# A change to a kernel

A Trainium2 kernel in raw Bass. Each change is traced through the code before it is run; then its result is given, and at the end why.

## The inputs

From the reference program:

~~~python
kernel_name = 'mk_metaformer_d2_conv_nchw96_d6ddd1'
~~~

The reference program's inputs, by name, type and shape:

~~~text
x: float32 [32, 96, 56, 56]
L0_conv_w_exp: float32 [576, 96]
L0_conv_g1: float32 [576]
L0_conv_b1: float32 [576]
L0_conv_m1: float32 [576]
L0_conv_v1: float32 [576]
L0_conv_w_dw: float32 [576, 1, 3, 3]
L0_conv_g2: float32 [576]
L0_conv_b2: float32 [576]
L0_conv_m2: float32 [576]
L0_conv_v2: float32 [576]
L0_conv_w_se1: float32 [24, 576]
L0_conv_b_se1: float32 [24]
L0_conv_w_se2: float32 [576, 24]
L0_conv_b_se2: float32 [576]
L0_conv_w_proj: float32 [96, 576]
L0_conv_g3: float32 [96]
L0_conv_b3: float32 [96]
L0_conv_m3: float32 [96]
L0_conv_v3: float32 [96]
L0_ffn_W1: float32 [384, 96]
L0_ffn_b1: float32 [384]
L0_ffn_W2: float32 [96, 384]
L0_ffn_b2: float32 [96]
L1_conv_w1: float32 [96, 96]
L1_conv_b1: float32 [96]
L1_conv_w21: float32 [96, 96]
L1_conv_b21: float32 [96]
L1_conv_w22: float32 [96, 96]
L1_conv_b22: float32 [96]
L1_conv_w3: float32 [96, 96]
L1_conv_b3: float32 [96]
L1_conv_gn1_w: float32 [96]
L1_conv_gn1_b: float32 [96]
L1_conv_gn2_w: float32 [96]
L1_conv_gn2_b: float32 [96]
L1_ffn_W1: float32 [384, 96]
L1_ffn_b1: float32 [384]
L1_ffn_W2: float32 [96, 384]
L1_ffn_b2: float32 [96]
~~~

## The kernel

This version passes the check below. Parts that the changes do not touch are left out, as marked.

~~~python
import concourse.bass as bass
from concourse import mybir
fp32, fp16, fp8, i32 = mybir.dt.float32, mybir.dt.float16, mybir.dt.float8e5, mybir.dt.int32
ALU = mybir.AluOpType
ACT = mybir.ActivationFunctionType
NIMG, C, HH, WW = 32, 96, 56, 56
NPOS = HH * WW
ROWS = 7
NT = HH // ROWS
TW = ROWS * WW
MID, SEH = 576, 24
NCH = MID // 128
CW = MID - NCH * 128
NCK = NCH + 1
PW = WW + 2
TAPS = 9
HALF = HH // 2
NT4 = HALF // ROWS
HID, NHC = 4 * C, 4 * C // 128
# ... lines 20 to 28 left out
RING = 3
def weave(*lists):
    at = [((n + 0.5) / len(x), j, s) for j, x in enumerate(lists) for n, s in enumerate(x)]
    return [s for _, _, s in sorted(at, key=lambda a: a[:2])]
def lagged(first, second, lag):
    out = []
    for t in range(NT + lag):
        if t < NT:
            out += first(t)
        if t >= lag:
# ... lines 39 to 133 stand in the diff
    WEXP = sb("w_exp", [C, MID], fp32)
    BN = sb("bn", [128, 8, NCK], fp32)
    SCB = sb("bn_affine", [128, 4, NCK], fp32)
    WDW = sb("w_dw", [128, NCK, TAPS], fp32)
    BSE2 = sb("b_se2", [128, NCK], fp32)
    WP = sb("w_proj", [128, NCK, C], fp32)
    WPS = sb("w_proj_gated", [128, NCK, C], fp32)
    SE1 = sb("w_se1", [128, NCK, SEH], fp32)
# ... lines 142 to 144 left out
    B3 = sb("bn3_bias", [C, 1], fp32)
    DG = sb("w_dw_diag", [128, TAPS, 128], fp32)
    CEN = sb("centering", [C, C], fp32)
# ... lines 148 to 150 left out
    VL1 = sb("v_l1", [C, 8], fp32)
    W3S = sb("w3_scaled", [C, C], fp32)
    W1Q = sb("w1_q", [C, 2, HID], fp8)
# ... lines 154 to 160 stand in the diff
    Y = {th: sb(f"rstd_{th}", [VR, VW], fp32) for th in "ab"}
    TMP = {th: sb(f"newton_{th}", [VR, VW], fp32) for th in "ab"}
    ST = sb("bn_stats", [C, NT, 6], fp32)
    GN = sb("gn_small", [C, 12], fp32)
    AG_M, AG_V, MU, DV, EV, GV, GY, GT, GA, GC, GM, B3C = range(12)
    banks = [nc.alloc_psum_tensor(f"bank{n}", [128, 512], fp32) for n in range(4)]
    ring, small = banks[:RING], banks[3]
    PB = nc.alloc_psum_tensor("b_banks", [128, 4, 512], fp32)
    VPS = {"a": small[0:C, 0:VW], "b": small[0:C, 128:128 + VW]}
    SEP1, SEP2 = small[0:SEH, 256:257], small[:, 260:260 + NCK]
    GNP = PB[0:C, 3, 400:404]
    names = """weights_loaded late_loaded constants_ready setup_dve setup_pool
# ... lines 173 to 178 left out
        combos_done gelus_done pair_added gelus_added w3_scaled conv3_done conv3_added""".split()
    sem = {n: nc.alloc_semaphore(n) for n in names}
# ... lines 181 to 183 left out
    stored = [nc.alloc_semaphore(f"stored{t}") for t in range(NT)]
    N_EXP = NCH * NT + NT4 + 1
# ... lines 186 to 192 stand in the diff
        return max(count, 0) if isinstance(count, int) else count
    def settle(eng, i):
        if not isinstance(i, int):
            eng.sem_inc(sem["settled"], 1)
    def tile(buf, t, p=C):
        return buf[0:p, t * TW:(t + 1) * TW]
    def mid_rows(n, r, rows, lo=0, hi=128, c=1):
        return Hm[n][lo:hi, :].rearrange("p (h w) -> p h w", w=PW)[:, r:r + rows, c:c + WW]
    def g_rows(r, rows):
        a = (r + 1) * GP + 1
        return G[:, a:a + rows * GP].rearrange("p (h w) -> p h w", w=GP)[:, :, 0:WW]
    def rows(ap):
        return ap.rearrange("p (h w) -> p h w", w=WW)
    def wait_bank(pe, prev, m):
        if prev is None:
            return
        (name, *a), back = prev
# ... lines 210 to 215 stand in the diff
        elif name == "expand4":
            pe.wait_ge(sem["activated1"], at(N_ACT1 * i + ACT0[NCH] + a[0] + 1))
        elif name == "halo4":
            pe.wait_ge(sem["activated1"], at(N_ACT1 * i + ACT0[NCH] + NT4 + 2))
        elif name == "dw4":
            pe.wait_ge(sem["activated2_4"], at(NT4 * i + a[0] + 1))
        elif name == "proj":
            pe.wait_ge(sem["layer0_done"], at(NT * i + a[0] + 1))
    def gpsimd_newton(y, v, tmp, s, base):
        n = 0
        for _ in range(3):
# ... lines 227 to 240 left out
    def vector_seed(y, v, s, base):
        nc.vector.wait_ge(sem[s], at(base + 1))
        nc.vector.tensor_scalar(y.bitcast(i32), v.bitcast(i32), 1, None, ALU.logical_shift_right)\
            .then_inc(sem[s], 1)
# ... lines 245 to 252 stand in the diff
            dram = var_dram_a if th == "a" else var_dram_b
            sp.dma_start(dram.rearrange("(r c) -> r c", c=VW), Y[th][:, :])\
                .then_inc(sem[f"rstd_stored_{th}"], 16)
            sp.wait_ge(sem[f"rstd_stored_{th}"], at(16 * count))
            settle(sp, i)
        def rstd_in(th, t, q, norm_before):
            buf = (RA if th == "a" else RB)[t % 2]
            sp.wait_ge(sem[f"normed_{th}"], at(norm_before))
            dram = var_dram_a if th == "a" else var_dram_b
            sp.dma_start(buf[:, :], dram[t * TW:(t + 1) * TW].partition_broadcast(C))\
# ... lines 263 to 270 stand in the diff
                rstd_out("a", NEWT * (n + 1), n + 1, None)
                sp.wait_ge(sem["layer0_done"], at(NT * a))
                settle(sp, i)
            elif name == "norm_a":
# ... lines 275 to 284 stand in the diff
                sp.wait_ge(sem["normed_b"], at(NT * q))
                rstd_out("b", NEWT * (q + 1), q + 1, None)
            elif name == "norm":
                L, t = arg
                rstd_in("b", t, None, NT * (3 * b + L) + t - 1)
            elif name == "shift":
                t = arg[0]
                sp.wait_ge(sem["gelu1_done"], at(NT // 2 * b + min((ROWS * t + ROWS) // (2 * ROWS) + 1, NT // 2)))
# ... lines 293 to 307 left out
            elif name == "proj":
                t = arg[0]
                if t == 0:
                    sp.wait_ge(sem["s_stored"], at(16 * NT * (a + 1)))
# ... lines 312 to 318 left out
            elif name == "add" and arg[0] == 1:
                t = arg[1]
# ... lines 321 to 327 stand in the diff
    def load_s(sp, a, t):
# ... lines 329 to 336 stand in the diff
            for j in range(VT):
                r = VT * t + j
# ... lines 339 to 344 stand in the diff
                if t == 0:
                    pe.wait_ge(sem["x_loaded"], at(16 * (n + 1)))
                wait_bank(pe, prev, i)
                mm(ring[bank][0:C, 0:TW], CEN[:, :], tile(XA, t), start=True, stop=True)\
                    .then_inc(sem["centered_a"], 1)
            elif name == "var_a":
                t = arg[0]
                if t == 0:
                    pe.wait_ge(sem["seed_a"], at(3 * n))
                    pe.wait_ge(sem["seed_b"], at(9 * b + 4))
                pe.wait_ge(sem["squared_a"], at(NT * n + t + 1))
                var_rows("a", t, SQA[t % 2])
            elif name == "expand":
# ... lines 358 to 361 left out
                wait_bank(pe, prev, i)
                mm(ring[bank][:, 0:TW], WEXP[:, 128 * k:128 * k + 128], tile(XCA, t), start=True, stop=True)\
                    .then_inc(sem["expanded"], 1)
            elif name == "expand4":
                t = arg[0]
                wait_bank(pe, prev, i)
                for h in range(2):
                    last = mm(ring[bank][CW * h:CW * h + CW, 0:TW], WEXP[:, 128 * NCH:MID],
                              tile(XCA, NT4 * h + t), start=True, stop=True)
                last.then_inc(sem["expanded"], 1)
            elif name == "halo4":
                wait_bank(pe, prev, i)
                for h, r in enumerate((HALF, HALF - 1)):
                    last = mm(ring[bank][CW * h:CW * h + CW, 0:WW], WEXP[:, 128 * NCH:MID],
                              XCA[:, r * WW:(r + 1) * WW], start=True, stop=True)
                last.then_inc(sem["expanded"], 1)
            elif name == "dw4":
                t = arg[0]
# ... lines 380 to 399 stand in the diff
                for k in range(NCK):
                    last = mm(SEP2[:, k:k + 1], SE2[:, 128 * k:128 * k + 128], S1[:, :], start=True, stop=True)
                last.then_inc(sem["se_matmul"], 1)
            elif name == "proj":
# ... lines 404 to 406 left out
                wait_bank(pe, prev, i)
                o = ring[bank][0:C, 0:TW]
                for k in range(NCH):
                    mm(o, WPS[:, k, :], tile(ACC[k], t, 128), start=(k == 0), stop=False)
                h = t // NT4
                mm(o, WPS[CW * h:CW * h + CW, NCH, :],
                   ACC4[CW * h:CW * h + CW, (t % NT4) * TW:(t % NT4 + 1) * TW], start=False, stop=True)\
                    .then_inc(sem["projected"], 1)
# ... lines 415 to 444 stand in the diff
                pe.wait_ge(sem["up_evacuated"], at(NT * (2 * b + f) + t))
                pe.wait_ge(sem["normed_b"], at(NT * (3 * b + 2 * f) + t + 1))
                settle(pe, i)
                for c in range(NHC):
                    last = mm(PB[:, c, 0:TW], W1Q[:, f, 128 * c:128 * c + 128], tile(XN8, t),
                              start=True, stop=True)
                last.then_inc(sem["up_done"], 1)
            elif name == "down":
                f, t = arg
                pe.wait_ge(sem["down_evacuated"], at(NT * (2 * b + f) + t))
                pe.wait_ge(sem["quantised"], at(NT * (2 * b + f) + t + 1))
                settle(pe, i)
                for c in range(NHC):
                    last = mm(PB[0:C, 3, 0:TW], W2Q[:, f, c, :], Q8[t % 2][:, c, :],
                              start=(c == 0), stop=(c == NHC - 1))
                last.then_inc(sem["down_done"], 1)
# ... lines 461 to 467 stand in the diff
            elif name == "gn":
                q = 2 * b + arg[0]
                for n_, col in ((1, AG_M), (4, EV)):
                    pe.wait_ge(sem["gn_vector"], at(GN_V * q + n_))
                    mm(GNP[:, n_ // 4:n_ // 4 + 1], MEAN[:, :], GN[:, col:col + 1], start=True, stop=True)\
                        .then_inc(sem["gn_matmul"], 1)
            elif name == "gn_weights":
# ... lines 475 to 477 left out
            elif name == "combo":
                t = arg[0]
                pe.wait_ge(shifted[t % 2], at(16 * N_SHIFT * (NT // 2 * b + t // 2 + 1)))
                for p in range(2):
# ... lines 482 to 485 left out
                    for v in range(2):
                        last = mm(rows(PB[0:C, 2 * p + v, 0:TW]), WL1[:, 1 + p, :],
                                  SH[t % 2][:, 2 * p + v, :].rearrange("p (h w) -> p h w", w=GP)[:, :, 0:WW],
                                  start=True, stop=True)
                    last.then_inc(sem["combos_done"], 1)
            elif name == "conv3":
                t = arg[0]
# ... lines 493 to 503 stand in the diff
            f(xc, src, ACT.Copy)
            f(sq, src, ACT.Square).then_inc(sem[s], 1)
        for (name, *arg), bank, _ in steps:
            if name == "center_a":
# ... lines 508 to 512 left out
                act.wait_ge(sem["centered_a"], at(NT * n + t + 1))
                center_out(ring[bank][0:C, 0:TW], tile(XCA, t), SQA[t % 2][:, :], "squared_a")
# ... lines 515 to 534 stand in the diff
            elif name == "halo4":
                act.wait_ge(sem["expanded"], at(N_EXP * a + MM0[NCH] + NT4 + 1))
                for h, r in enumerate((2 + HALF, 1)):
                    lo, hi = CW * h, CW * h + CW
                    f(mid_rows(0, r, 1, lo, hi), rows(ring[bank][lo:hi, 0:WW]), ACT.Silu,
# ... lines 540 to 559 stand in the diff
                f(S1[:, :], SEP1, ACT.Silu, scale=1.0 / NPOS, bias=BSE1[:, :]).then_inc(sem["se_scalar"], 1)
            elif name == "se3":
                act.wait_ge(sem["se_vector"], at(3 * a + 1))
# ... lines 563 to 572 stand in the diff
                act.wait_ge(sem["quantised"], at(q - 1))
                act.wait_ge(sem["up_done"], at(q + 1))
                f(Y16[t % 2][:, :, :], PB[:, 0:NHC, 0:TW], ACT.Copy).then_inc(sem["up_evacuated"], 1)
# ... lines 576 to 583 left out
            elif name == "down":
# ... lines 585 to 588 left out
                f(Y2[t % 2][:, :], PB[0:C, 3, 0:TW], ACT.Copy).then_inc(sem["down_evacuated"], 1)
# ... lines 590 to 596 left out
            elif name == "gelu1":
# ... lines 598 to 600 left out
                r = g_rows(2 * ROWS * u, 2 * ROWS)
                f(r, r, ACT.Gelu, scale=GN[:, GA:GA + 1], bias=GN[:, GC:GC + 1]).then_inc(sem["gelu1_done"], 1)
# ... lines 603 to 614 stand in the diff
            dve.wait_ge(sem[f"rstd_{th}"], at(NEWT * q))
            dve.wait_ge(sem[f"rstd_stored_{th}"], at(16 * q))
            s = f"seed_{th}"
            v.tensor_scalar(V[th][:, :], VPS[th][0:VR, :], 1.0 / C, eps, ALU.mult, ALU.add).then_inc(sem[s], 1)
            vector_seed(Y[th][:, :], V[th][:, :], s, 3 * q)
        for (name, *arg), bank, _ in steps:
            if name == "rstd_a":
                seed("a", n, EPS_LNC)
            elif name == "norm_a":
                t = arg[0]
                dve.wait_ge(rstd_loaded["a"][t % 2], at(16 * (NT // 2 * n + t // 2 + 1)))
# ... lines 626 to 646 stand in the diff
            elif name == "se2":
                dve.wait_ge(sem["se_matmul"], at(2 * a + 2))
                v.tensor_tensor(GATE[:, 0, :], SEP2, BSE2[:, :], ALU.add).then_inc(sem["se_vector"], 1)
            elif name == "se3":
                dve.wait_ge(sem["se_scalar"], at(2 * a + 2))
                v.tensor_scalar(GATE[:, 2, :], GATE[:, 1, :], 0.5, 0.5, ALU.mult, ALU.add)\
                    .then_inc(sem["se_vector"], 1)
                dve.wait_ge(sem["se_vector"], at(3 * a + 2))
                dve.wait_ge(sem["projected"], at(NT * a))
                v.tensor_tensor(WPS[:, :, :], WP[:, :, :],
                                GATE[:, 2, :].unsqueeze(2).to_broadcast([128, NCK, C]), ALU.mult)\
# ... lines 658 to 667 stand in the diff
                seed("b", 3 * b + arg[0], EPS_B[arg[0]])
            elif name == "norm":
                L, t = arg
                if L == 1:
                    dve.wait_ge(rstd_loaded["b"][t % 2], at(16 * (NT // 2 * (3 * b + L) + t // 2 + 1)))
                    v.tensor_tensor(tile(XCB, t), tile(XCB, t), RB[t % 2][:, :], ALU.mult)\
                        .then_inc(sem["normed_b"], 1)
                else:
                    dve.wait_ge(sem["up_done"], at(NT * (2 * b + L // 2)))
                    dve.wait_ge(rstd_loaded["b"][t % 2], at(16 * (NT // 2 * (3 * b + L) + t // 2 + 1)))
                    settle(dve, i)
                    v.tensor_tensor(tile(XN8, t), tile(XCB, t), RB[t % 2][:, :], ALU.mult, saturate=False)\
                        .then_inc(sem["normed_b"], 1)
            elif name == "quant":
                g, t = arg
                q = NT * (2 * b + g) + t
                dve.wait_ge(sem["up_evacuated"], at(q + 1))
                for c in range(NHC):
                    last = v.tensor_scalar(Y16[t % 2][:, c, :], Y16[t % 2][:, c, :], B1Q[:, g, c:c + 1], 0.0,
                                           ALU.add, ALU.max)
                last.then_inc(sem["biased"], 1)
            elif name == "add":
                g, t = arg
                q = NT * (2 * b + g) + t
                dve.wait_ge(sem["down_evacuated"], at(q + 1))
# ... lines 693 to 697 left out
            elif name == "conv1":
                t = arg[0]
                dve.wait_ge(sem["conv1_evacuated"], at(NT * b + t + 1))
                v.bn_stats(ST[:, t, :], g_rows(ROWS * t, ROWS)).then_inc(sem["stats_done"], 1)
            elif name == "gn":
# ... lines 703 to 713 left out
                v.bn_aggr(GN[:, AG_M:AG_V + 1], ST[:, :, :]).then_inc(sem["gn_vector"], 1)
# ... lines 715 to 718 left out
                v.scalar_tensor_tensor(out=col(EV), in0=col(DV), scalar=col(DV), in1=col(AG_V),
                                       op0=ALU.mult, op1=ALU.add).then_inc(sem["gn_vector"], 1)
# ... lines 721 to 724 left out
            elif name == "gn_weights":
                dve.wait_ge(sem["gn_pool"], at(GN_P * (2 * b + 2)))
                v.tensor_scalar(W3S[:, :], WL1[:, 3, :], GN[:, GA:GA + 1], None, ALU.mult)\
                    .then_inc(sem["w3_scaled"], 1)
                dve.wait_ge(sem["gn_matmul"], at(5 * (b + 1)))
                v.tensor_tensor(GN[:, B3C:B3C + 1], GNP[:, 2:3], VL1[:, 3:4], ALU.add)\
# ... lines 731 to 749 stand in the diff
                th, q = ("a", n) if name == "rstd_a" else ("b", 3 * b + arg[0])
                pool.wait_ge(sem[f"seed_{th}"], at(3 * (q + 1)))
                gpsimd_newton(Y[th][:, :], V[th][:, :], TMP[th][:, :], f"rstd_{th}", NEWT * q)
            elif name == "norm_a":
                t = arg[0]
                pool.wait_ge(sem["normed_a"], at(NT * n + t + 1))
                g.tensor_tensor(tile(XA, t), tile(XA, t), tile(XCA, t), ALU.add).then_inc(sem["xplus_a"], 1)
            elif name == "gn":
                q = 2 * b + arg[0]
                base = GN_P * q
                if arg[0]:
                    pool.wait_ge(sem["gelu1_done"], at(NT // 2 * (b + 1)))
                else:
                    pool.wait_ge(sem["w3_scaled"], at(2 * b))
                pool.wait_ge(sem["gn_vector"], at(GN_V * (q + 1)))
                def col(c):
                    return GN[:, c:c + 1]
                gpsimd_newton(col(GY), col(GV), col(GT), "gn_pool", base)
                pool.wait_ge(sem["gn_pool"], at(base + NEWT))
                gain = VL1[:, 4 + 2 * arg[0]:5 + 2 * arg[0]]
                offset = VL1[:, 5 + 2 * arg[0]:6 + 2 * arg[0]]
                g.tensor_tensor(col(GA), col(GY), gain, ALU.mult).then_inc(sem["gn_pool"], 1)
                pool.wait_ge(sem["gn_pool"], at(base + NEWT + 1))
                g.tensor_tensor(col(GT), col(GA), col(MU), ALU.mult).then_inc(sem["gn_pool"], 1)
                pool.wait_ge(sem["gn_pool"], at(base + NEWT + 2))
                g.tensor_tensor(col(GC), offset, col(GT), ALU.subtract).then_inc(sem["gn_pool"], 1)
# ... lines 776 to 788 stand in the diff
             (SE2[:, :], w["w_se2"]), (BSE1[:, :], w["b_se1"]), (BN3[:, :], w["bn3"]),
             (bn3_rows, w["bn3_gv"].partition_broadcast(128)), (WL1[:, :, :], w["w_l1"]),
             (VL1[:, :], w["v_l1"]), (w1_raw, w["w1"]), (w2_raw, w["w2"]), (b1_raw, w["b1"]),
             (b2_raw, w["b2"])]
    n_pool_setup = 9
    rv, ry, rt = (ACC[2][:, 256 * n:256 * n + 2 * NCK + 1 + C] for n in range(3))
    q8_tmp = Q8[0][:, 0, 0:2 * NHC]
    q8_tmp2 = Q8[1][0:C, 0, 0:2]
    def setup_vector(dve):
# ... lines 798 to 811 left out
        for _ in range(3):
# ... lines 813 to 835 left out
        then(v.tensor_copy(q8_tmp2, b2_raw, saturate=False))
        v.tensor_copy(B2Q[:, :], q8_tmp2).then_inc(sem["constants_ready"], 1)
        dve.wait_ge(sem["constants_ready"], 1)
    def setup_gpsimd(pool):
        g = nc.gpsimd
        g.memset(CEN[:, :], -1.0 / C).then_inc(sem["setup_pool"], 1)
# ... lines 842 to 851 left out
        g.memset(Hm[1][:, :], 0.0).then_inc(sem["setup_pool"], 1)
# ... lines 853 to 878 stand in the diff
            for dst, src in loads:
                sp.dma_start(dst, src).then_inc(sem["weights_loaded"], 16)
            run(sp, sync_steps)
            for t in range(NT):
                sp.wait_ge(stored[t], 16 * NIMG)
        @block.gpsimd
        def _(pool):
            setup_gpsimd(pool)
            pool.wait_ge(sem["constants_ready"], 1)
            run(pool, gpsimd_steps)
        @block.vector
        def _(dve):
# ... lines 891 to 894 left out
        def _(act):
            act.wait_ge(sem["constants_ready"], 1)
# ... lines 897 to 899 left out
        def _(pe):
            pe.wait_ge(sem["constants_ready"], 1)
            pe.wait_ge(sem["late_loaded"], 1)
            run(pe, tensor_steps)
def kernel(**inputs):
# ... lines 905 to 908 left out
    def chunks(v):
        full = v[:NCH * 128].reshape(NCH, 128, *v.shape[1:])
        last = np.concatenate([v[NCH * 128:]] * 2)[None]
# ... lines 912 to 938 left out
    var_a = nc.dram_tensor("rstd_row_a", (NPOS,), fp32).ap()
# ... lines 940 to 943 left out
~~~

## The check

Each version is built for the chip and then run in the instruction-level simulator with its race detector on. The run must end, and the outputs must be finite and agree with the reference within bounds. A version can fail by a data race, a semaphore race, a deadlock, NaN or inf, wrong values, a read of memory that it has not written, or a refusal by the build. The simulator fills memory that was never written with NaN and refuses most reads of bytes that still belong to an earlier tile.

## Change 1, to the kernel above

~~~diff
--- before.py
+++ after.py
@@ -39,95 +39,103 @@
             out += second(t - lag)
     return out
 def schedule(do_a, do_b, do_next):
-    dw = [[("dw", k, j) for j in range(TAPS)] if do_a else [] for k in range(NCH)]
-    silu2 = [[("silu2", k)] if do_a else [] for k in range(NCH)]
+    def halves(k):
+        return [("dw", k, h, j) for h in range(2) for j in range(TAPS)] if do_a else []
+    dw0, dw1, dw2, dw3 = (halves(k) for k in range(NCH))
+    dw0 = dw0[TAPS:]
+    next_dw = [("dw", 0, 0, j) for j in range(TAPS)] if do_next else []
+    silu2 = [[("silu2", k, h) for h in range(2)] if do_a else [] for k in range(NCH)]
     expand = [[("expand", k, t) for t in range(NT)] if do_a else [] for k in range(NCH)]
     expand4 = [("pad4",)] + [("expand4", t) for t in range(NT4)] + [("halo4",)] if do_a else []
-    dw4 = [("dw4", t) for t in range(NT4)] if do_a else []
+    dw4 = [s for t in range(NT4) for s in (("dw4", t), ("dw4_more", t, 3), ("dw4_more", t, 6))] if do_a else []
     se = [("se1",), ("se2",), ("se3",)] if do_a else []
-    proj = [("proj", t) for t in range(NT)] if do_a else []
-    def ln(n):
-        return lagged(lambda t: [("center", n, t)], lambda t: [("var", n, t)], 1) + [("rstd", n)]
-    def norm(n):
-        return [("norm", n, t) for t in range(NT)]
     def ffn(f):
         n = 2 * f
+        lags = 3 if f else 5
         return [[("norm", n, t), ("up", f, t)] * (t < NT) + [("quant", f, t - 1)] * (1 <= t <= NT)
-                + [("down", f, t - 2)] * (2 <= t <= NT + 1) + [("add", f, t - 3)] * (t >= 3)
-                for t in range(NT + 3)]
+                + [("down", f, t - 2)] * (2 <= t <= NT + 1) + [("add", f, t - 3)] * (3 <= t <= NT + 2)
+                + ([("center", 1, t - 4)] * (4 <= t <= NT + 3) + [("var", 1, t - 5)] * (t >= 5)) * (f == 0)
+                for t in range(NT + lags)]
     b = do_b
-    next_ln = lagged(lambda t: [("center_a", t)], lambda t: [("var_a", t)], 1) + [("rstd_a",)] if do_next else []
+    next_ln = lagged(lambda t: [("center_a", t)], lambda t: [("var_a", t)], 1) if do_next else []
     next_expand = lagged(lambda t: [("norm_a", t)], lambda t: [("expand", 0, t)], 1) if do_next else []
-    f0 = sum(ffn(0), []) if b else []
+    f0 = ffn(0) if b else [[]] * (NT + 5)
     f1 = ffn(1) if b else [[]] * (NT + 3)
-    conv1 = lagged(lambda t: [("norm", 1, t)], lambda t: [("conv1", t)], 1) if b else []
+    conv1 = lagged(lambda t: [("norm", 1, t)], lambda t: [("conv1", t)], 1)
     combos = [("gelu1", 0)] + [s for t in range(NT) for s in
                                ([("gelu1", t // 2 + 1)] if t % 2 == 0 and t // 2 + 1 < NT // 2 else [])
                                + [("shift", t)] + ([("combo", t - 1)] if t else [])
-                               + ([("sum", t - 2)] if t > 1 else [])] \
-        + [("combo", NT - 1), ("sum", NT - 2), ("sum", NT - 1)]
-    combos = combos if b else []
+                               + ([("sum", t - 3)] if t > 2 else [])] \
+        + [("combo", NT - 1), ("sum", NT - 3), ("sum", NT - 2), ("sum", NT - 1)]
     ln2 = []
     for t in range(NT + 2):
         ln2 += [("conv3", t)] * (t < NT) + [("center", 2, t - 1)] * (1 <= t <= NT) + [("var", 2, t - 2)] * (t > 1)
-    ln2 = ln2 + [("rstd", 2)] if b else []
-    def if_b(x):
-        return x if b else []
-    out = [("load_x",)] if do_next else []
-    out += weave(dw[0][:4], if_b(ln(0)))
-    out += weave(expand[1], dw[0][4:6])
-    out += weave(dw[0][6:], f0[:10])
-    out += silu2[0]
-    out += weave(expand4, dw[1][:1], f0[10:18])
-    out += weave(dw4[:3], dw[1][1:4], f0[18:])
-    out += weave(dw[1][4:7], if_b(ln(1)))
-    out += weave(dw4[3:] + expand[2], dw[1][7:])
-    out += silu2[1]
-    out += weave(dw[2][:3], conv1)
-    out += if_b([("gn", 0)])
-    out += weave(expand[3], dw[2][3:5])
-    out += weave(dw[2][5:], combos)
-    out += if_b([("gn", 1)])
-    out += silu2[2]
-    out += weave(next_ln, dw[3][:3])
-    out += if_b([("gn_weights",)])
-    out += weave(ln2, dw[3][3:6])
-    out += weave(next_expand, dw[3][6:])
-    out += silu2[3] + f1[0] + f1[1] + se
-    for t in range(2, NT + PROJ_LAG):
-        out += f1[t] if t < NT + 3 else []
-        out += proj[t - PROJ_LAG:t - PROJ_LAG + 1] if t >= PROJ_LAG else []
-    return out
-PROJ_LAG = 4
-USES_RING = ("center_a", "expand", "expand4", "halo4", "dw4", "proj")
+    def if_b(*x):
+        return list(x) if b else []
+    def flat(groups):
+        return sum(groups, [])
+    out = if_b(("rstd", 0))
+    out += weave(expand[1], dw0[:6]) + silu2[0][:1]
+    out += weave(flat(f0[:2]), dw0[6:])
+    out += silu2[0][1:] + ([("load_x",)] if do_next else [])
+    out += weave(flat(f0[2:6]), expand4, dw1[:5])
+    out += weave(flat(f0[6:]), dw1[5:12], dw4[:7])
+    out += if_b(("rstd", 1))
+    out += weave(dw1[12:16], dw4[7:])
+    out += weave(conv1 if b else [], dw1[16:], expand[2])
+    out += if_b(("gn", 0))
+    out += weave(expand[3], dw2[:4])
+    out += weave(combos if b else [], dw2[4:17], next_ln)
+    out += if_b(("gn", 1))
+    out += [("rstd_a",)] if do_next else []
+    out += silu2[1] + dw2[17:] + silu2[2][:1] + dw3[:2]
+    out += if_b(("gn_weights",))
+    out += weave(ln2 if b else [], dw3[2:8])
+    out += if_b(("rstd", 2))
+    out += silu2[2][1:] + weave(dw3[8:], next_expand)
+    out += silu2[3] + f1[0] + se[:1] + f1[1] + se[1:]
+    tail = []
+    for t in range(NT + 2):
+        tail += [("proj", t)] * (t < NT) + [("center", 0, t - 1)] * (1 <= t <= NT) + [("var", 0, t - 2)] * (t > 1)
+    out += weave(tail if do_a else [], flat(f1[2:]))
+    return out[:-12] + weave(out[-12:], next_dw)
+USES_RING = ("center_a", "center", "expand", "expand4", "halo4", "dw4", "proj")
 def with_ring(steps, before):
     users = list(before)
     out = []
     for s in steps:
         if s[0] in USES_RING:
-            prev = users[-RING] if len(users) >= RING else None
-            out.append((s, len(users) % RING, prev))
-            users.append((s, 0))
+            prev = users[-RING][:2] if len(users) >= RING else None
+            bank = (users[-1][2] + 1) % RING if users else 0
+            out.append((s, bank, prev))
+            users.append((s, 0, bank))
+        elif s[0] == "dw4_more":
+            held = [u for u in users[-RING:] if u[0] == ("dw4", s[1])]
+            out.append((s, held[0][2], None))
         else:
             out.append((s, None, None))
-    return out, [(s, 1) for s, _ in users]
+    return out, [(s, 1, bank) for s, _, bank in users[-RING:]]
 def program(nc, x, w, out, s_dram, var_dram_a, var_dram_b):
     sb = nc.alloc_sbuf_tensor
-    XA = sb("x_a", [C, NPOS], fp32)
+    X = [sb(f"x{n}", [C, NPOS], fp32) for n in range(2)]
     XCA = sb("xc_a", [C, NPOS], fp32)
     Hm = [sb(f"mid{n}", [128, PW * PW], fp32) for n in range(2)]
     ACC = [sb(f"conv{k}", [128, NPOS], fp32) for k in range(NCH)]
     ACC4 = sb("conv4", [128, HALF * WW], fp32)
     SQA = [sb(f"sq_a{n}", [C, TW], fp32) for n in range(2)]
     RA = [sb(f"r_a{n}", [C, TW], fp32) for n in range(2)]
-    XB = sb("x_b", [C, NPOS], fp32)
     XCB = sb("xc_b", [C, NPOS], fp32)
     XN8 = sb("xn8", [C, NPOS], fp8)
     G = sb("g", [C, GLEN], fp32)
     SH = [sb(f"shifted{n}", [C, 4, SW], fp32) for n in range(2)]
-    T = [sb(f"gelus{n}", [C, 2, TW], fp32) for n in range(2)]
-    Y16 = [sb(f"hidden{n}", [128, NHC, TW], fp16) for n in range(2)]
-    Q8 = [sb(f"hidden8_{n}", [128, NHC, TW], fp8) for n in range(2)]
+    n16, n8 = NHC * TW, NHC * TW // 2
+    HB = sb("hidden", [128, n16 + n8], fp32)
+    hidden16 = HB[:, 0:n16].bitcast(fp16).rearrange("p (r c n) -> p r c n", r=2, c=NHC)
+    hidden8 = HB[:, n16:n16 + n8].bitcast(fp8).rearrange("p (r c n) -> p r c n", r=2, c=NHC)
+    Y16 = [hidden16[:, n, :, :] for n in range(2)]
+    Q8 = [hidden8[:, n, :, :] for n in range(2)]
+    T0 = sb("gelus", [C, 4 * TW], fp32)
+    T = [buf[0:C, 0:4 * TW].rearrange("p (k v n) -> p k v n", k=2, v=2) for buf in (T0, HB)]
     Y2 = [sb(f"ffn_out{n}", [C, TW], fp16) for n in range(2)]
     SQB = [sb(f"sq_b{n}", [C, TW], fp32) for n in range(2)]
     RB = [sb(f"r_b{n}", [C, TW], fp32) for n in range(2)]
@@ -154,7 +162,7 @@
     W2Q = sb("w2_q", [128, 2, NHC, C], fp8)
     B1Q = sb("b1_q", [128, 2, NHC], fp32)
     B2Q = sb("b2_q", [C, 2], fp32)
-    SUMS = sb("pool_sums", [128, NCH + NT4], fp32)
+    SUMS = sb("pool_sums", [128, 2 * NCH + NT4], fp32)
     S1 = sb("se_hidden", [SEH, 1], fp32)
     GATE = sb("gate", [128, 3, NCK], fp32)
     V = {th: sb(f"var_{th}", [VR, VW], fp32) for th in "ab"}
@@ -186,7 +194,7 @@
     N_ACT1 = NCH * NT + NT4 + 2
     MM0 = (0, NT, 2 * NT + NT4 + 1, 3 * NT + NT4 + 1, 2 * NT)
     ACT0 = (0, NT, 2 * NT + NT4 + 2, 3 * NT + NT4 + 2, 2 * NT)
-    N_DW = NCH * TAPS
+    N_DW = NCH * 2 * TAPS
     N_SHIFT = 9
     GN_V, GN_P = 7, NEWT + 3
     def at(count):
@@ -210,6 +218,9 @@
         i = m - back
         if name == "center_a":
             pe.wait_ge(sem["squared_a"], at(NT * (i + 1) + a[0] + 1))
+        elif name == "center":
+            L, t = a
+            pe.wait_ge(sem["squared_b"], at(NT * (3 * i if L == 0 else 3 * (i - 1) + L) + t + 1))
         elif name == "expand":
             k, t = a
             pe.wait_ge(sem["activated1"], at(N_ACT1 * (i + (k == 0)) + ACT0[k] + t + 1))
@@ -245,8 +256,9 @@
         nc.vector.wait_ge(sem[s], at(base + 2))
         nc.vector.tensor_scalar(y.bitcast(i32), y.bitcast(i32), -1.0, RSQRT_SEED, ALU.mult, ALU.add)\
             .then_inc(sem[s], 1)
-    def sync_steps(sp, steps, i):
+    def sync_steps(sp, steps, i, parity):
         a, b, n = i, i - 1, i + 1
+        XA, XB = X[parity], X[1 - parity]
         has_next = any(s[0][0] == "norm_a" for s in steps)
         def rstd_out(th, base_newton, count, m_norm):
             sp.wait_ge(sem[f"rstd_{th}"], at(base_newton))
@@ -263,8 +275,11 @@
                 .then_inc(rstd_loaded[th][t % 2], 16)
         for (name, *arg), _, _ in steps:
             if name == "load_x":
-                sp.wait_ge(sem["s_stored"], at(16 * NT * n))
-                settle(sp, i)
+                for t in range(NT):
+                    sp.wait_ge(stored[t], at(16 * b))
+                    settle(sp, i)
+                if parity == 0 and isinstance(i, int):
+                    sp.wait_ge(sem["constants_ready"], 1)
                 sp.dma_start(XA[:, :], x[n, :, :]).then_inc(sem["x_loaded"], 16)
             elif name == "rstd_a":
                 sp.wait_ge(sem["normed_a"], at(NT * n))
@@ -275,10 +290,10 @@
                 t = arg[0]
                 rstd_in("a", t, None, NT * n + t - 1 if t >= 2 else 0)
                 if t >= 2:
-                    store_s(sp, n, t - 2)
+                    store_s(sp, n, t - 2, XA)
                 if t == NT - 1:
-                    store_s(sp, n, t - 1)
-                    store_s(sp, n, t)
+                    store_s(sp, n, t - 1, XA)
+                    store_s(sp, n, t, XA)
             elif name == "rstd":
                 L = arg[0]
                 q = 3 * b + L
@@ -321,7 +336,7 @@
                 sp.wait_ge(sem["ffn_added"], at(2 * NT * b + NT + t + 1))
                 settle(sp, i)
                 sp.dma_start(out[b, :, t * TW:(t + 1) * TW], tile(XB, t)).then_inc(stored[t], 16)
-    def store_s(sp, n, t):
+    def store_s(sp, n, t, XA):
         sp.wait_ge(sem["xplus_a"], at(NT * n + t + 1))
         settle(sp, n)
         sp.dma_start(s_dram[n, :, t * TW:(t + 1) * TW], tile(XA, t)).then_inc(sem["s_stored"], 16)
@@ -329,8 +344,9 @@
         sp.wait_ge(sem["layer0_done"], at(NT * a + t - 1 if t >= 2 else 0))
         settle(sp, a)
         sp.dma_start(RA[t % 2][:, :], s_dram[a, :, t * TW:(t + 1) * TW]).then_inc(s_loaded[t % 2], 16)
-    def tensor_steps(pe, steps, i):
+    def tensor_steps(pe, steps, i, parity):
         a, b, n = i, i - 1, i + 1
+        XA, XB = X[parity], X[1 - parity]
         has_next = any(s[0][0] == "norm_a" for s in steps)
         mm = nc.tensor.matmul
         def var_rows(th, t, sq):
@@ -339,6 +355,12 @@
                 last = mm(VPS[th], ROW[:, VR - 1 - r:VR - 1 - r + C], sq[:, j * VW:(j + 1) * VW],
                           start=(r == 0), stop=(r == VR - 1))
             last.then_inc(sem[f"varsummed_{th}"], 1)
+        def taps4(bank, t, first):
+            for j in range(first, first + 3):
+                dy, dx = divmod(j, 3)
+                last = mm(ring[bank][:, 0:TW], DG[:, j, :], mid_rows(0, 1 + ROWS * t + dy, ROWS, c=dx),
+                          start=(j == 0), stop=(j == TAPS - 1))
+            return last
         for (name, *arg), bank, prev in steps:
             if name == "center_a":
                 t = arg[0]
@@ -380,20 +402,21 @@
                 pe.wait_ge(sem["activated1"], at(N_ACT1 * a + ACT0[NCH] + NT4 + 2))
                 pe.wait_ge(sem["pads_cleared"], at(2 * (a + 1)))
                 wait_bank(pe, prev, i)
-                for j in range(TAPS):
-                    dy, dx = divmod(j, 3)
-                    last = mm(ring[bank][:, 0:TW], DG[:, j, :], mid_rows(0, 1 + ROWS * t + dy, ROWS, c=dx),
-                              start=(j == 0), stop=(j == TAPS - 1))
-                last.then_inc(sem["convolved4"], 1)
+                taps4(bank, t, 0)
+            elif name == "dw4_more":
+                t, j = arg
+                last = taps4(bank, t, j)
+                if j + 3 == TAPS:
+                    last.then_inc(sem["convolved4"], 1)
             elif name == "se1":
-                pe.wait_ge(sem["activated2"], at(NCH * (a + 1)))
+                pe.wait_ge(sem["activated2"], at(2 * NCH * (a + 1)))
                 pe.wait_ge(sem["activated2_4"], at(NT4 * (a + 1)))
                 pe.wait_ge(sem["seed_b"], at(9 * b + 7))
                 if has_next:
                     pe.wait_ge(sem["seed_a"], at(3 * n + 1))
-                for j in range(NCH + NT4):
-                    last = mm(SEP1, SE1[:, min(j, NCH), :], SUMS[:, j:j + 1], start=(j == 0),
-                              stop=(j == NCH + NT4 - 1))
+                for j in range(2 * NCH + NT4):
+                    last = mm(SEP1, SE1[:, min(j // 2, NCH), :], SUMS[:, j:j + 1], start=(j == 0),
+                              stop=(j == 2 * NCH + NT4 - 1))
                 last.then_inc(sem["se_matmul"], 1)
             elif name == "se2":
                 pe.wait_ge(sem["se_scalar"], at(2 * a + 1))
@@ -415,30 +438,22 @@
             elif name == "center":
                 L, t = arg
                 if L == 0:
-                    pe.wait_ge(sem["layer0_done"], at(NT * b + t + 1))
+                    pe.wait_ge(sem["layer0_done"], at(NT * a + t + 1))
                 elif L == 1:
                     pe.wait_ge(sem["ffn_added"], at(2 * NT * b + t + 1))
                 else:
                     pe.wait_ge(sem["conv3_added"], at(NT * b + t + 1))
-                if L == 2:
-                    if t >= 2:
-                        pe.wait_ge(sem["squared_b"], at(NT * (3 * b + L) + t - 1))
-                elif t >= 4:
-                    pe.wait_ge(sem["squared_b"], at(NT * (3 * b + L) + t - 3))
-                else:
-                    f = 2 * b + (L == 1)
-                    pe.wait_ge(sem["up_evacuated"], at(NT * f))
-                    pe.wait_ge(sem["down_evacuated"], at(NT * f))
-                bk = t % 4 if L < 2 else 2 + t % 2
-                mm(PB[0:C, bk, 0:TW], CEN[:, :], tile(XB, t), start=True, stop=True)\
+                wait_bank(pe, prev, i)
+                mm(ring[bank][0:C, 0:TW], CEN[:, :], tile(XB if L else XA, t), start=True, stop=True)\
                     .then_inc(sem["centered_b"], 1)
             elif name == "var":
                 L, t = arg
-                if t == 0:
-                    pe.wait_ge(sem["seed_b"], at(3 * (3 * b + L)))
-                    if L == 2 and has_next:
+                q = 3 * b + L if L else 3 * a
+                if t == 0:
+                    pe.wait_ge(sem["seed_b"], at(3 * q))
+                    if L != 1 and has_next:
                         pe.wait_ge(sem["seed_a"], at(3 * n + 1))
-                pe.wait_ge(sem["squared_b"], at(NT * (3 * b + L) + t + 1))
+                pe.wait_ge(sem["squared_b"], at(NT * q + t + 1))
                 var_rows("b", t, SQB[t % 2])
             elif name == "up":
                 f, t = arg
@@ -461,7 +476,10 @@
             elif name == "conv1":
                 t = arg[0]
                 pe.wait_ge(sem["normed_b"], at(NT * (3 * b + 1) + t + 1))
-                pe.wait_ge(sem["squared_b"], at(NT * (3 * b + 1) + t + 5)) if t < 4 else \
+                if t == 0:
+                    pe.wait_ge(sem["up_evacuated"], at(NT * (2 * b + 1)))
+                    pe.wait_ge(sem["down_evacuated"], at(NT * (2 * b + 1)))
+                elif t >= 4:
                     pe.wait_ge(sem["conv1_evacuated"], at(NT * b + t - 3))
                 mm(PB[0:C, t % 4, 0:TW], WL1[:, 0, :], tile(XCB, t), start=True, stop=True)\
                     .then_inc(sem["conv1_done"], 1)
@@ -493,11 +511,11 @@
                 if t == 0:
                     pe.wait_ge(sem["w3_scaled"], at(2 * (b + 1)))
                     pe.wait_ge(sem["gelus_done"], at(2 * NT * (b + 1)))
-                if t >= 2:
-                    pe.wait_ge(sem["conv3_added"], at(NT * b + t - 1))
-                mm(PB[0:C, t % 2, 0:TW], W3S[:, :], tile(XCB, t), start=True, stop=True)\
+                if t >= 4:
+                    pe.wait_ge(sem["conv3_added"], at(NT * b + t - 3))
+                mm(PB[0:C, t % 4, 0:TW], W3S[:, :], tile(XCB, t), start=True, stop=True)\
                     .then_inc(sem["conv3_done"], 1)
-    def scalar_steps(act, steps, i):
+    def scalar_steps(act, steps, i, parity):
         a, b, n = i, i - 1, i + 1
         f = nc.scalar.activation
         def center_out(src, xc, sq, s):
@@ -515,20 +533,18 @@
             elif name == "expand":
                 k, t = arg
                 m = n if k == 0 else a
-                if t == 0:
-                    if k == 0:
-                        act.wait_ge(sem["convolved"], at(N_DW * m - TAPS))
-                    elif k == 2:
-                        act.wait_ge(sem["convolved4"], at(NT4 * (m + 1)))
-                    else:
-                        act.wait_ge(sem["convolved"], at(N_DW * m + TAPS * (k - 1)))
+                if k == 2:
+                    act.wait_ge(sem["convolved4"], at(NT4 * (m + 1)))
+                elif t in (0, NT4 - 1):
+                    before = N_DW * m + TAPS * 2 * (k - 2) if k == 3 else N_DW * (m - 1) + TAPS * 2 * (k + 2)
+                    act.wait_ge(sem["convolved"], at(before + TAPS * (1 if t == 0 else 2)))
                 act.wait_ge(sem["expanded"], at(N_EXP * m + MM0[k] + t + 1))
                 f(mid_rows(k % 2, 1 + ROWS * t, ROWS), rows(ring[bank][:, 0:TW]), ACT.Silu,
                   scale=SCB[:, 0, k:k + 1], bias=SCB[:, 2, k:k + 1]).then_inc(sem["activated1"], 1)
             elif name == "expand4":
                 t = arg[0]
                 if t == 0:
-                    act.wait_ge(sem["convolved"], at(N_DW * a + TAPS))
+                    act.wait_ge(sem["convolved"], at(N_DW * a + 2 * TAPS))
                 act.wait_ge(sem["expanded"], at(N_EXP * a + MM0[NCH] + t + 1))
                 f(mid_rows(0, 2 + ROWS * t, ROWS), rows(ring[bank][:, 0:TW]), ACT.Silu,
                   scale=SCB[:, 0, NCH:NCK], bias=SCB[:, 2, NCH:NCK]).then_inc(sem["activated1"], 1)
@@ -540,20 +556,21 @@
                       scale=SCB[lo:hi, 0, NCH:NCK], bias=SCB[lo:hi, 2, NCH:NCK])\
                         .then_inc(sem["activated1"], 1)
             elif name == "silu2":
-                k = arg[0]
-                if k == 0:
+                k, h = arg
+                if k == 0 and h == 0:
                     act.wait_ge(sem["se_matmul"], at(2 * a))
-                act.wait_ge(sem["convolved"], at(N_DW * a + TAPS * (k + 1)))
-                f(ACC[k][:, :], ACC[k][:, :], ACT.Silu, scale=SCB[:, 1, k:k + 1], bias=SCB[:, 3, k:k + 1],
-                  accum_out=SUMS[:, k:k + 1]).then_inc(sem["activated2"], 1)
-            elif name == "dw4":
+                act.wait_ge(sem["convolved"], at(N_DW * a + TAPS * (2 * k + h + 1)))
+                acc = ACC[k][:, h * HALF * WW:(h + 1) * HALF * WW]
+                f(acc, acc, ACT.Silu, scale=SCB[:, 1, k:k + 1], bias=SCB[:, 3, k:k + 1],
+                  accum_out=SUMS[:, 2 * k + h:2 * k + h + 1]).then_inc(sem["activated2"], 1)
+            elif name == "dw4_more" and arg[1] + 3 == TAPS:
                 t = arg[0]
                 if t == 0:
                     act.wait_ge(sem["projected"], at(NT * a))
                     act.wait_ge(sem["se_matmul"], at(2 * a))
                 act.wait_ge(sem["convolved4"], at(NT4 * a + t + 1))
                 f(tile(ACC4, t, 128), ring[bank][:, 0:TW], ACT.Silu, scale=SCB[:, 1, NCH:NCK],
-                  bias=SCB[:, 3, NCH:NCK], accum_out=SUMS[:, NCH + t:NCH + t + 1])\
+                  bias=SCB[:, 3, NCH:NCK], accum_out=SUMS[:, 2 * NCH + t:2 * NCH + t + 1])\
                     .then_inc(sem["activated2_4"], 1)
             elif name == "se1":
                 act.wait_ge(sem["se_matmul"], at(2 * a + 1))
@@ -563,10 +580,12 @@
                 f(GATE[:, 1, :], GATE[:, 0, :], ACT.Tanh, scale=0.5).then_inc(sem["se_scalar"], 1)
             elif name == "center":
                 L, t = arg
-                act.wait_ge(sem["varsummed_b"], at(NT * (3 * b + L) + t - 1))
-                act.wait_ge(sem["centered_b"], at(NT * (3 * b + L) + t + 1))
-                bk = t % 4 if L < 2 else 2 + t % 2
-                center_out(PB[0:C, bk, 0:TW], tile(XCB, t), SQB[t % 2][:, :], "squared_b")
+                q = 3 * b + L if L else 3 * a
+                if L == 0:
+                    act.wait_ge(sem["normed_b"], at(NT * (q - 1) + t + 1))
+                act.wait_ge(sem["varsummed_b"], at(NT * q + t - 1))
+                act.wait_ge(sem["centered_b"], at(NT * q + t + 1))
+                center_out(ring[bank][0:C, 0:TW], tile(XCB, t), SQB[t % 2][:, :], "squared_b")
             elif name == "up":
                 g, t = arg
                 q = NT * (2 * b + g) + t
@@ -603,12 +622,14 @@
             elif name == "combo":
                 t = arg[0]
                 for p in range(2):
-                    act.wait_ge(sem["gelus_added"] if p == 0 else sem["pair_added"], at(NT * b + t))
+                    act.wait_ge(sem["gelus_added"], at(NT * b + t - 1))
                     act.wait_ge(sem["combos_done"], at(2 * (NT * b + t) + p + 1))
-                    f(T[p][:, :, :], PB[0:C, 2 * p:2 * p + 2, 0:TW], ACT.Gelu, bias=VL1[:, 1 + p:2 + p])\
+                    f(T[t % 2][:, p, :, :], PB[0:C, 2 * p:2 * p + 2, 0:TW], ACT.Gelu, bias=VL1[:, 1 + p:2 + p])\
                         .then_inc(sem["gelus_done"], 1)
-    def vector_steps(dve, steps, i):
+    def vector_steps(dve, steps, i, parity):
         a, b, n = i, i - 1, i + 1
+        XA, XB = X[parity], X[1 - parity]
+        has_next = any(s[0][0] == "norm_a" for s in steps)
         v = nc.vector
         def seed(th, q, eps):
             dve.wait_ge(sem[f"varsummed_{th}"], at(NT * (q + 1)))
@@ -626,21 +647,23 @@
                 v.tensor_tensor(tile(XCA, t), tile(XCA, t), RA[t % 2][:, :], ALU.mult)\
                     .then_inc(sem["normed_a"], 1)
             elif name == "dw":
-                k, j = arg
+                k, h, j = arg
+                m = n if k == 0 and h == 0 else a
                 dy, dx = divmod(j, 3)
-                src = mid_rows(k % 2, dy, HH, c=dx)
-                acc = rows(ACC[k][:, :])
+                src = mid_rows(k % 2, HALF * h + dy, HALF, c=dx)
+                acc = rows(ACC[k][:, h * HALF * WW:(h + 1) * HALF * WW])
+                before = N_DW * m + TAPS * (2 * k + h)
                 if j == 0:
-                    dve.wait_ge(sem["activated1"], at(N_ACT1 * a + ACT0[k] + NT))
+                    dve.wait_ge(sem["activated1"], at(N_ACT1 * m + ACT0[k] + (NT if h else NT4 + 1)))
                     if k == 0:
-                        dve.wait_ge(sem["projected"], at(NT * a))
+                        dve.wait_ge(sem["projected"], at(NT * m if h else NT * (m - 1) + NT4))
                     v.tensor_scalar(acc, src, WDW[:, k, j:j + 1], None, ALU.mult).then_inc(sem["convolved"], 1)
                 else:
-                    dve.wait_ge(sem["convolved"], at(N_DW * a + TAPS * k + j))
+                    dve.wait_ge(sem["convolved"], at(before + j))
                     v.scalar_tensor_tensor(out=acc, in0=src, scalar=WDW[:, k, j:j + 1], in1=acc,
                                            op0=ALU.mult, op1=ALU.add).then_inc(sem["convolved"], 1)
             elif name == "pad4":
-                dve.wait_ge(sem["convolved"], at(N_DW * a + TAPS))
+                dve.wait_ge(sem["convolved"], at(N_DW * a + 2 * TAPS))
                 for h, r in enumerate((1, 2 + HALF)):
                     v.memset(Hm[0][CW * h:CW * h + CW, r * PW:(r + 1) * PW], 0.0)\
                         .then_inc(sem["pads_cleared"], 1)
@@ -658,10 +681,11 @@
                     .then_inc(sem["se_vector"], 1)
             elif name == "proj":
                 t = arg[0]
+                if t == 0 and has_next:
+                    dve.wait_ge(sem["s_stored"], at(16 * NT * (n + 1)))
                 dve.wait_ge(s_loaded[t % 2], at(16 * (NT // 2 * a + t // 2 + 1)))
-                dve.wait_ge(stored[t], at(16 * a))
                 dve.wait_ge(sem["projected"], at(NT * a + t + 1))
-                v.scalar_tensor_tensor(out=tile(XB, t), in0=ring[bank][0:C, 0:TW], scalar=B3[:, :],
+                v.scalar_tensor_tensor(out=tile(XA, t), in0=ring[bank][0:C, 0:TW], scalar=B3[:, :],
                                        in1=RA[t % 2][:, :], op0=ALU.add, op1=ALU.add)\
                     .then_inc(sem["layer0_done"], 1)
             elif name == "rstd":
@@ -731,19 +755,17 @@
                     .then_inc(sem["w3_scaled"], 1)
             elif name == "sum":
                 t = arg[0]
-                dve.wait_ge(sem["pair_added"], at(NT * b + t + 1))
-                v.tensor_tensor(tile(XCB, t), T[0][:, 0, :], T[0][:, 1, :], ALU.add)\
-                    .then_inc(sem["gelus_added"], 1)
                 dve.wait_ge(sem["gelus_added"], at(NT * b + t + 1))
                 v.bn_stats(ST[:, t, :], tile(XCB, t)).then_inc(sem["stats_done"], 1)
             elif name == "conv3":
                 t = arg[0]
                 dve.wait_ge(sem["conv3_done"], at(NT * b + t + 1))
-                v.scalar_tensor_tensor(out=tile(XB, t), in0=PB[0:C, t % 2, 0:TW], scalar=GN[:, B3C:B3C + 1],
+                v.scalar_tensor_tensor(out=tile(XB, t), in0=PB[0:C, t % 4, 0:TW], scalar=GN[:, B3C:B3C + 1],
                                        in1=tile(XB, t), op0=ALU.add, op1=ALU.add)\
                     .then_inc(sem["conv3_added"], 1)
-    def gpsimd_steps(pool, steps, i):
+    def gpsimd_steps(pool, steps, i, parity):
         a, b, n = i, i - 1, i + 1
+        XA, XB = X[parity], X[1 - parity]
         g = nc.gpsimd
         for (name, *arg), _, _ in steps:
             if name in ("rstd_a", "rstd"):
@@ -776,13 +798,17 @@
             elif name == "combo":
                 t = arg[0]
                 pool.wait_ge(sem["gelus_done"], at(2 * (NT * b + t + 1)))
-                g.tensor_tensor(T[0][:, :, :], T[0][:, :, :], T[1][:, :, :], ALU.add)\
+                gl = T[t % 2]
+                g.tensor_tensor(gl[:, 0, :, :], gl[:, 0, :, :], gl[:, 1, :, :], ALU.add)\
                     .then_inc(sem["pair_added"], 1)
-    w1_raw = XB[:, 0:2 * HID].rearrange("p (f n) -> p f n", f=2)
+                pool.wait_ge(sem["pair_added"], at(NT * b + t + 1))
+                g.tensor_tensor(tile(XCB, t), gl[:, 0, 0, :], gl[:, 0, 1, :], ALU.add)\
+                    .then_inc(sem["gelus_added"], 1)
+    w1_raw = X[0][:, 0:2 * HID].rearrange("p (f n) -> p f n", f=2)
     w2_raw = ACC[0][:, 0:2 * NHC * C].rearrange("p (f c n) -> p f c n", f=2, c=NHC)
     bn3_rows = ACC[0][:, 600:600 + 2 * C]
     b1_raw = ACC[0][:, 1000:1000 + 2 * NHC].rearrange("p (f c) -> p f c", f=2)
-    b2_raw = XB[:, 1000:1002]
+    b2_raw = X[0][:, 1000:1002]
     ident = ACC[1][:, 0:128]
     loads = [(WEXP[:, :], w["w_exp"]), (BN[:, :, :], w["bn"]), (WDW[:, :, :], w["w_dw"]),
              (BSE2[:, :], w["b_se2"]), (WP[:, :, :], w["w_proj"]), (SE1[:, :, :], w["w_se1"]),
@@ -853,26 +879,25 @@
         pool.wait_ge(sem["setup_pool"], n_pool_setup)
         g.memset(ROW[:, VR - 1:VR], 1.0).then_inc(sem["late_loaded"], 1)
         pool.wait_ge(sem["late_loaded"], 1)
-    parts = {
-        "first": with_ring(schedule(False, False, True), [])[0],
-    }
-    expand0_tail = [(s, 1) for s, r, _ in parts["first"] if r is not None][-RING:]
-    n_first = sum(r is not None for _, r, _ in parts["first"])
-    parts["first"] = [(s, None if r is None else (r - n_first) % RING, p) for s, r, p in parts["first"]]
-    parts["second"], tail = with_ring(schedule(True, False, True), expand0_tail)
-    parts["third"], tail = with_ring(schedule(True, True, True), tail[-RING:])
-    parts["loop"], tail = with_ring(schedule(True, True, True), tail[-RING:])
-    assert sum(r is not None for _, r, _ in parts["loop"]) % RING == 0
-    parts["last_a"], tail = with_ring(schedule(True, True, False), tail[-RING:])
-    parts["last_b"], _ = with_ring(schedule(False, True, False), tail[-RING:])
+    parts = {}
+    parts["first"], tail = with_ring(schedule(False, False, True), [])
+    parts["second"], tail = with_ring(schedule(True, False, True), tail)
+    parts["third"], tail = with_ring(schedule(True, True, True), tail)
+    bank = tail[-1][2]
+    parts["loop"], tail = with_ring(schedule(True, True, True), tail)
+    assert tail[-1][2] == bank
+    parts["last_a"], tail = with_ring(schedule(True, True, False), tail)
+    parts["last_b"], _ = with_ring(schedule(False, True, False), tail)
     def run(eng, steps_of):
-        steps_of(eng, parts["first"], -1)
-        steps_of(eng, parts["second"], 0)
-        steps_of(eng, parts["third"], 1)
-        with eng.Fori(2, NIMG - 1) as i:
-            steps_of(eng, parts["loop"], i)
-        steps_of(eng, parts["last_a"], NIMG - 1)
-        steps_of(eng, parts["last_b"], NIMG)
+        steps_of(eng, parts["first"], -1, 1)
+        steps_of(eng, parts["second"], 0, 0)
+        steps_of(eng, parts["third"], 1, 1)
+        steps_of(eng, parts["loop"], 2, 0)
+        with eng.Fori(3, NIMG - 2, 2) as i:
+            steps_of(eng, parts["loop"], i, 1)
+            steps_of(eng, parts["loop"], i + 1, 0)
+        steps_of(eng, parts["last_a"], NIMG - 1, (NIMG - 1) % 2)
+        steps_of(eng, parts["last_b"], NIMG, NIMG % 2)
     with nc.Block() as block:
         @block.sync
         def _(sp):
~~~

### Trace

1. Hunks in order.
- `schedule`: each `dw` is split in two halves; `silu2` is halved; `dw4` becomes `dw4` plus two `dw4_more`; `center` L=0 moves to the tail; `next_dw` ends the iteration.
- `with_ring`: `center` joins the ring, and bank numbers are carried along.
- Buffers: `X[0..1]` replace XA/XB, chosen by parity. `HB` holds Y16, Q8 and `T[1]`. SUMS gains NCH columns.
- N_DW is 72, and `wait_bank` gains `center`.
- Sync: `load_x` waits on `stored[t]` instead of `s_stored`; `store_s` takes XA.
- PE: `taps4`, `se1` over 12 columns, `center` in the ring, `var` with q, `conv1` waits, `conv3` on four banks.
- ACT: expand waits, `silu2` halves, `center`, `combo` into `T[t % 2]`.
- DVE: `dw` halves, `proj` into XA with an `s_stored` wait, `sum`.
- Pool: both additions. Setup: raw weights in X[0]. `run`: an unrolled pair.

2. Loop cover. `Fori(3, NIMG - 2, 2)` takes 3, 5, ..., 29 and each trip runs i and i+1, so 3..30. The calls before give -1, 0, 1, 2, and 31 and 32 follow. Parity equals i mod 2 throughout. The assertion keeps the ring bank constant across a loop part.

3. X lifetimes. At i, XA=X[i%2] takes x[i+1], later layer 0 of image i. At i+1 that buffer is XB, and it is stored out. At i+2 `load_x` waits `stored[t]` for 16*(i+1), that is images 0..i. Setup uses X[0]; i=-1 loads X[1], and i=0 waits `constants_ready`. Before `proj` overwrites XA at i, DVE waits `s_stored` for 16*NT*(n+1). These hold.

4. Space. HB is 1176+588=1764 words, 7056 bytes, equal to the old Y16 (4704) plus Q8 (2352). T0 is 6272 bytes, equal to both old T buffers. The sum is neutral apart from SUMS.

5. Does `T[1]` (1568 words) hit live FFN data? ACT has evacuated every `down` of f0 before combos, so PE has read Q8. For f1, `up` needs `normed_b` of L=2, behind conv3, behind `w3_scaled`, behind bn_aggr, behind bn_stats, which waits `gelus_added`. Pool has finished reading T[1]. Within combos, ACT waits `gelus_added` at NT*b+t-1: combos 0..t-2 are summed, exactly the previous user of `T[t % 2]`.

6. Hm halves. dw h=0 reads rows 0..29, h=1 rows 28..57. Expand tiles 0..2 write rows 1..21 and wait for h=0; tile 3 writes 22..28 and waits `TAPS * 2`. For k=0, `N_DW*(m-1)+36` is the start of k=2; for k=1, +54 is the start of k=3; for k=3, `N_DW*m+18` is k=1. h=0 starts after NT4+1=5 tiles (rows to 35). Correct.

7. ACC. dw(0,0) of n waits `projected` at NT*(m-1)+4: tiles 0..3 are exactly the first half. h=1 waits all 8, and later k follow on DVE. SUMS columns 0..7 map by j//2 to k, 8..11 to 4. Correct.

8. Can the ring deadlock on a held dw4 bank? PE would stop if a third later user came before `dw4_more` 6. `f0[6:]` has 29 steps, with centers at 0.19, 0.43, 0.60, 0.74, 0.84, 0.91. dw4(0) spans 0.07..0.36 (one center), dw4(1) 0.50..0.79 (two), and dw4(2) starts at 0.93 and finishes in a weave whose only ring user, dw4(3), comes after its last taps. At most two follow, so `held[0]` exists and no wait is circular.

9. center L=0 in the tail: q=3a follows 3b+2 and matches next iteration's `rstd 0`. ACT waits `normed_b` NT*(q-1)+t+1 before overwriting XCB. The tail has 24 steps and `flat(f1[2:])` 35; center 7 sits at 0.90, norm 7 at 0.70, and center 3 at 0.44 against norm 3 at 0.13. No cycle.

10. Small bank. var L=0 waits seed_b 3q and seed_a 3n+1; var_a waits 9b+4, the L=1 seed's read; L=2 waits seed_a; se1 waits 9b+7. Readers are gone before PE writes. The tail's var(0,0) follows proj(0) on PE; its gate wait is in left-out lines. For conv3, bank 3 held GNP, and `w3_scaled` 2(b+1) includes DVE's read of it. For conv1, t=0 waits both evacuations, so banks 0..3 are free.

11. XCB written by Pool: conv1 has read every tile before stats 0, gn and gelu1. conv3 is behind `w3_scaled`, hence behind every `gelus_added`. Ordered.

12. The removed wait. Old `load_x` held `s_stored` at 16*NT*n, so at i=0 sync waited for 128, all stores of image 0, before any store of image 1. What replaces it? `stored[t]` at 16*b is 0 at i=0. The new DVE wait runs in `proj`, and the first `proj` is at i=0, so image 0's stores are awaited by nobody during i=-1.

13. At i=0 sync issues image 1's eight stores on the same `s_stored`, in the norm_a steps; `store_s` waits only `xplus_a`. Then `proj` t=0 waits `s_stored` at 16*NT*(a+1)=128 and loads `s_dram[0]` tiles 0 and 1, whose `layer0_done` wait is 0. Up to 256 increments may be outstanding, 128 per image, and any 128 meet the wait. The Trainium skill's DMA page says completion is not FIFO per issuing engine, and that two DMAs in flight sharing one semaphore can fill each other's count. No printed line orders image 0's stores before this wait.

14. Does it repeat later? At i=1, DVE's wait at i=0 for 256 has passed before `layer0_done`, which sync observed. From then on each image is known stored. Only i=0 is open, and in ordinary timing image 0's stores landed long before.

15. Weighing. Memory, ring, parity and halo counts close. The one opening is `s_stored` at i=0, where image 1's increments can meet the wait meant for image 0, leaving the s_dram load unordered too. Values should still be right, so a detector report is the likely form, a semaphore race first. A detector that follows only actual completion order would let it pass, so the forecast is moderate.

Verdict before the run: it fails with a semaphore race (chance of passing: 46 in 100).

### Result

The version deadlocked.

~~~text
DeadlockException: Deadlock detected!
simulate(): machine quiescent with 22 timeline(s) still parked — deadlock:
  core 0 I-11465: parked on SemWait { wait: SyncWait { sync_type: semaphore, id: 113, ant_name: Some("normed_a"), wait_mode: sem_ge_imm, wait_value: Some(4), wait_reg: None }, receive_overhead_ns: 12 }
  core 0 I-2037: parked on SemWait { wait: SyncWait { sync_type: semaphore, id: 113, ant_name: Some("normed_a"), wait_mode: sem_ge_imm, wait_value: Some(4), wait_reg: None }, receive_overhead_ns: 35 }
  core 0 I-3963: parked on SemWait { wait: SyncWait { sync_type: semaphore, id: 117, ant_name: Some("activated1"), wait_mode: sem_ge_imm, wait_value: Some(5), wait_reg: None }, receive_overhead_ns: 11 }
[cut]
~~~

## Trying a fix

The `activated1` wait for 5 is the Vector engine's `dw` (0, 0, 0) in part `first`: `ACT0[0] + NT4 + 1` is 5. One `normed_a` wait for 4 is Pool's `norm_a` 3; the other is likely the Tensor engine's `expand` 3. With `do_a` false, `tail` is empty, so `return out[:-12] + weave(out[-12:], next_dw)` reaches into the 16-step `next_expand`. Its last 12 steps begin `expand` 1, `norm_a` 3; the first `dw` sorts at 0.056, between 0.042 and 0.125. The Vector engine therefore awaits `expand` 4 while still owing `norm_a` 3 and 4. The repair must put every `norm_a` before that wait. Appending `next_dw` when `do_a` is false does this and keeps the weave in the parts whose `tail` fills those 12 steps. Only `first` combines `do_next` with no `do_a`.

~~~diff
--- before.py
+++ after.py
@@ -99,4 +99,6 @@
         tail += [("proj", t)] * (t < NT) + [("center", 0, t - 1)] * (1 <= t <= NT) + [("var", 0, t - 2)] * (t > 1)
     out += weave(tail if do_a else [], flat(f1[2:]))
+    if not do_a:
+        return out + next_dw
     return out[:-12] + weave(out[-12:], next_dw)
 USES_RING = ("center_a", "center", "expand", "expand4", "halo4", "dw4", "proj")
~~~

All eight `norm_a` steps now precede the first `dw`, so `activated1` can reach 5. Step and semaphore counts, ring order and space stay the same, and in `last_b` `next_dw` is empty. The deadlock hid the opening of steps 12 and 13: at i=0 image 1's `s_stored` increments can meet the wait for 128 while image 0's stores are unawaited. A semaphore race there is quite possible, which keeps the chance near even. Chance of passing: 46 in 100.

The patched version passed the check.

The run confirms that appending `next_dw` ends the deadlock; no chip run was made. "The repair must put every `norm_a` before that wait" is false: the wait for 5 needs `norm_a` 0 to 4. The patch gives up interleaving with the rest; a later place in the weave would do. Sync's `rstd_in("a", 5, ...)` also waits for `normed_a` 4 (`NT * n + t - 1`), so either `normed_a` line may be its; the Tensor engine's wait is left out. In the parts that hold both images the last 12 steps are `f1` steps as well as `tail` steps, so `tail` does not fill them alone; what matters is that they begin after `next_expand`.

## Why change 1 failed

A wait cannot be met by an increment that depends on work standing behind that wait in the same engine's queue. The Trainium skill's PSUM page calls the VectorE queue strict FIFO, so a chip would hang too; the cyclic waits come from the code, and no chip run is shown. Before the change, every `dw` on an image's first channel group came in the part after the one that expanded it, behind all eight `norm_a` steps.

The trace in hindsight. Step 1 reduced the slice to "`next_dw` ends the iteration", and no step expanded part "first". Step 2 listed i = -1 only for loop cover. Step 7 checked the dw(0,0) wait on `projected`, and step 6 its rows ("h=0 starts after NT4+1=5 tiles"). Neither asked whether the `norm_a` steps feeding those five tiles come earlier on the same queue. Steps 8 and 9 placed steps by hand only in parts whose lists are filled. Writing out `next_expand` with `do_a` and `do_b` false would have shown the order.

Steps 12 to 14 named a semaphore race on `s_stored` at i = 0. The patched version keeps those lines, and the check did not object. Those steps, and the try after them, missed an order. Sync issues `load_x` of image 1 after image 0's stores, and the Tensor engine's `center_a` 0 waits for `x_loaded` at 32 before any work that leads to image 1's stores. By the Trainium skill's DMA page, each of these 96-partition transfers runs on all 16 engines, and a completion increment lands only after every earlier write from its engine. So image 0's data and increments land before image 1's stores are issued, and "No printed line orders image 0's stores before this wait" is false on that rule. Step 15's "The one opening is `s_stored` at i=0" was false: the trace never saw the cycle, which does not depend on timing.

To carry over. When a schedule builder slices the end of a list by a fixed count, expand it for every part, including those whose optional lists are empty. Then check that no step waits for work produced behind it on its own engine's queue.
